# A change to a kernel

A Trainium2 kernel in Tile. Each change is traced through the code before it is run; then its result is given, and at the end why.

## The inputs

From the reference program:

~~~python
kernel_name = 'mk_macaron_d1_jaxref_r8_b676f5'
~~~

The reference program's inputs, by name, type and shape:

~~~text
L0_attn_x: float32 [8, 1024, 128]
L0_attn_W_q: float32 [512, 128]
L0_attn_W_k: float32 [512, 128]
L0_attn_W_v: float32 [128, 128]
L0_attn_W_alpha_w: float32 [512, 128]
L0_attn_W_alpha_b: float32 [512]
L0_attn_W_o: float32 [128, 128]
L0_ffn_q_node_w: float32 [15, 128]
L0_ffn_q_node_b: float32 [15]
L0_ffn_q_w1: float32 [16, 128, 64]
L0_ffn_q_b1: float32 [16, 64]
L0_ffn_q_w2: float32 [16, 64, 128]
L0_ffn_q_b2: float32 [16, 128]
L0_ffn_k_node_w: float32 [15, 128]
L0_ffn_k_node_b: float32 [15]
L0_ffn_k_w1: float32 [16, 128, 64]
L0_ffn_k_b1: float32 [16, 64]
L0_ffn_k_w2: float32 [16, 64, 128]
L0_ffn_k_b2: float32 [16, 128]
L0_ffn_v_node_w: float32 [15, 128]
L0_ffn_v_node_b: float32 [15]
L0_ffn_v_w1: float32 [16, 128, 64]
L0_ffn_v_b1: float32 [16, 64]
L0_ffn_v_w2: float32 [16, 64, 128]
L0_ffn_v_b2: float32 [16, 128]
~~~

## The kernel

This version passes the check below.

~~~python
import math
from contextlib import ExitStack
import concourse.bass as bass
import concourse.tile as tile
from concourse import mybir
from concourse.bass import ds
from concourse._compat import with_exitstack
F32 = mybir.dt.float32
F32R = mybir.dt.float32r
F16 = mybir.dt.float16
BF16 = mybir.dt.bfloat16
I32 = mybir.dt.int32
AF = mybir.ActivationFunctionType
ALU = mybir.AluOpType
AX = mybir.AxisListType
PSUM = bass.MemoryType.PSUM
DRAM = bass.MemoryType.DRAM
SYNC = mybir.DependencyInfo(mybir.DependencyClass.Sync, mybir.DependencyReason.DATA)
NOSYNC = mybir.DependencyInfo(mybir.DependencyClass.NoSync, mybir.DependencyReason.DATA)
PE = mybir.EngineType.PE
SP = mybir.EngineType.SP
P = 128
D = 128
S = 1024
TB = S // P
GB = 2
GT = GB * TB
NP = 3
NL = 16
HW = 64
NLP = NP * NL
NT = GT + NL - 1
NH = 8
DH = 64
EPS_LN = 1e-5
ONE_EPS = 1.0 + 1e-8
NEG = -3.0e38
MAGIC = 12582912.0
XS = 1024.0
WHY = "leaf numbers are clamped to 0..15 when they are computed"
C_ID, C_REQ, C_RM, C_LI, C_J, C_PB, C_TRI, C_PATH = 0, 128, 176, 224, 240, 241, 242, 370
NCON, NCONST = 242, 418
TRACE = []
@with_exitstack
def macaron(ctx: ExitStack, tc: tile.TileContext, a: dict, NB: int = 8):
    nc = tc.nc
    x_in, out = a["x"], a["out"]
    NG = NB // GB
    NTOK = NB * TB
    def pool(name, bufs, **kw):
        return ctx.enter_context(tc.tile_pool(name=name, bufs=bufs, **kw))
    cp = pool("const", 1)
    drp = pool("dram", 1, space=DRAM)
    nc.scalar.preload_act_table_set("natural_log_exp_and_others")
    x_sb = cp.tile([P, NTOK, D], F32, name="x_sb")
    xv = x_in.rearrange("b (t p) d -> p (b t) d", p=P)
    con = cp.tile([P, NCON], F32, name="con")
    nc.sync.dma_start(con, a["con"][:, :NCON])
    for b in range(NB):
        nc.scalar.dma_start(x_sb[:, b * TB : (b + 1) * TB, :], xv[:, b * TB : (b + 1) * TB, :])
    ident = con[:, C_ID : C_ID + P]
    tri = cp.tile([P, P], BF16, name="tri")
    path = cp.tile([NLP, NLP], BF16, name="path")
    with tc.tile_pool(name="prep0", bufs=1) as pp:
        tmp = pp.tile([P, NCONST - NCON], F32, name="tmp")
        nc.sync.dma_start(tmp, a["con"][:, NCON:])
        nc.vector.tensor_copy(tri, tmp[:, C_TRI - NCON : C_TRI - NCON + P])
        nc.vector.tensor_copy(path, tmp[:NLP, C_PATH - NCON : C_PATH - NCON + NLP])
    ones = cp.tile([P, P], BF16, name="ones")
    nc.vector.memset(ones, 1.0)
    req = con[:, C_REQ : C_REQ + NLP]
    rmask = con[:, C_RM : C_RM + NLP]
    epsc = cp.tile([P, 1], F32, name="epsc")
    nc.vector.memset(epsc, EPS_LN)
    nodew = cp.tile([P, NLP], F32, name="nodew")
    nodeb = cp.tile([NLP, 1], F32, name="nodeb")
    b1s = cp.tile([NLP, HW], F32, name="b1s")
    w2 = cp.tile([P, NLP * D], F32, name="w2")
    w1d = drp.tile([NLP * P, 2 * HW], F16, name="w1d")
    nc.sync.dma_start(nodew, a["nodew"])
    nc.sync.dma_start(nodeb, a["nodeb"])
    nc.sync.dma_start(b1s, a["b1"])
    nc.vector.memset(w2[HW:P, :], 0.0)
    nc.sync.dma_start(w2[: HW + 1, :], a["w2"])
    nc.vector.tensor_scalar_mul(nodew, nodew, 1.0 / XS)
    with tc.tile_pool(name="prep", bufs=1) as pp:
        w1 = pp.tile([P, NLP, HW], F32, name="w1")
        nc.sync.dma_start(w1, a["w1"].rearrange("l d h -> d l h"))
        amax = pp.tile([P, 1], F32, name="amax")
        nc.vector.tensor_reduce(amax, w1, AX.XY, ALU.max, apply_absolute_value=True)
        gmax = pp.tile([P, 1], F32, name="gmax")
        from concourse import bass_isa
        nc.gpsimd.partition_all_reduce(gmax, amax, P, bass_isa.ReduceOp.max)
        nc.vector.tensor_scalar_max(gmax, gmax, 2.0**-60)
        p2 = pp.tile([P, 1], F32, name="p2")
        nc.vector.tensor_scalar(p2.bitcast(I32), gmax.bitcast(I32), 0x7F800000, None, ALU.bitwise_and)
        sw = pp.tile([P, 1], F32, name="sw")
        nc.vector.reciprocal(sw, p2)
        nc.vector.tensor_scalar_mul(sw, sw, 2.0**14)
        w1s = pp.tile([P, NLP, HW], F32, name="w1s")
        nc.vector.tensor_scalar(w1s, w1, sw, None, ALU.mult)
        w1hl = pp.tile([P, NLP, 2, HW], F16, name="w1hl")
        nc.scalar.copy(w1hl[:, :, 0, :], w1s)
        nc.vector.tensor_tensor(w1hl[:, :, 1, :], w1s, w1hl[:, :, 0, :], ALU.subtract)
        nc.sync.dma_start(
            w1d.rearrange("(l p) f -> p l f", p=P), w1hl.rearrange("p l k h -> p l (k h)")
        )
        nc.vector.tensor_scalar(b1s, b1s, sw[:NLP], XS, ALU.mult, ALU.mult)
        isw = pp.tile([P, 1], F32, name="isw")
        nc.vector.tensor_scalar_mul(isw, p2, 2.0**-14 / XS)
        nc.vector.memset(isw[HW:P], 1.0)
        nc.vector.tensor_scalar(w2[:, : 2 * NL * D], w2[:, : 2 * NL * D], isw, None, ALU.mult)
        nc.vector.tensor_scalar(w2[:, 2 * NL * D :], w2[:, 2 * NL * D :], isw, 0.5, ALU.mult, ALU.mult)
    wqka = cp.tile([P, 3, 2, NH * DH], F32R, name="wqka")
    bal = cp.tile([P, NH * DH], F32R, name="bal")
    onel = cp.tile([P, P], F32R, name="onel")
    wv = cp.tile([P, 2, D], F32R, name="wv")
    wo = cp.tile([P, D], F32, name="wo")
    nc.sync.dma_start(wo, a["wo"])
    with tc.tile_pool(name="prep2", bufs=1) as pp:
        wf = pp.tile([P, 3, NH * DH], F32, name="wf")
        nc.sync.dma_start(wf, a["wqka"].rearrange("k d h -> d k h"))
        for k in range(3):
            nc.scalar.copy(wqka[:, k, 0, :], wf[:, k, :])
            nc.vector.tensor_tensor(wqka[:, k, 1, :], wf[:, k, :], wqka[:, k, 0, :].bitcast(F32), ALU.subtract)
        wvf = pp.tile([P, D], F32, name="wvf")
        nc.sync.dma_start(wvf, a["wv"])
        nc.scalar.copy(wv[:, 0, :], wvf)
        nc.vector.tensor_tensor(wv[:, 1, :], wvf, wv[:, 0, :].bitcast(F32), ALU.subtract)
        bf = pp.tile([P, NH * DH], F32, name="bf")
        nc.vector.memset(bf, 0.0)
        nc.sync.dma_start(bf[0:1, :], a["ba"])
        nc.sync.dma_start(bf[32:33, :], a["ba"])
        bh = pp.tile([P, NH * DH], F32R, name="bh")
        nc.vector.tensor_copy(bh, bf)
        nc.vector.tensor_copy(bal, bf)
        nc.vector.tensor_tensor(bal[32:64, :], bf[32:64, :], bh[32:64, :].bitcast(F32), ALU.subtract)
        of = pp.tile([P, P], F32, name="of")
        nc.vector.memset(of, 0.0)
        nc.vector.memset(of[0:1, :], 1.0)
        nc.vector.memset(of[32:33, :], 1.0)
        nc.vector.tensor_copy(onel, of)
    NSETS = 2
    xsd = [[drp.tile([NT * P, 2 * D], F16, name=f"xsd{s}{p}") for p in range(NP)] for s in range(NSETS)]
    ysd = [[drp.tile([NT * P, D], F32, name=f"ysd{s}{p}") for p in range(NP)] for s in range(NSETS)]
    zero = cp.tile([P, 2 * D], F16, name="zero")
    nc.vector.memset(zero, 0.0)
    for s in range(NSETS):
        for p in range(NP):
            nc.scalar.dma_start(
                xsd[s][p].rearrange("(t p) f -> p t f", p=P),
                zero[:, None, :].broadcast_to([P, NT, 2 * D]),
            )
    NHID = 4
    hid = [cp.tile([P, P], F32, name=f"hid{i}") for i in range(NHID)]
    for h in hid:
        nc.vector.memset(h, 0.0)
        nc.vector.memset(h[HW : HW + 1, :], 1.0)
    hid_n = [0]
    sm = pool("small", 4)
    lnp = pool("ln", 2)
    rtp = pool("route", 2)
    ffp = pool("ff", 2)
    wp = pool("w1", 8)
    ynp = pool("yn", 1)
    atp = pool("att", 1)
    at2 = pool("att2", 2)
    sbp = pool("stb", 1)
    sb2 = pool("stb2", 2)
    psS = pool("psS", 1, space=PSUM)
    psT = pool("psT", 2, space=PSUM)
    psM = pool("psM", 4, space=PSUM)
    def ln_stats(b, w):
        st = lnp.tile([P, TB, 6], F32, name=f"st{w}")
        mv = lnp.tile([P, TB, 2], F32, name=f"mv{w}")
        for i in range(TB):
            nc.vector.bn_stats(st[:, i, :], x_sb[:, b * TB + i, :])
            nc.vector.bn_aggr(mv[:, i, :], st[:, i, :])
        ve = lnp.tile([P, TB], F32, name=f"ve{w}")
        nc.vector.tensor_scalar_add(ve, mv[:, :, 1], EPS_LN)
        r = lnp.tile([P, TB], F32, name=f"r{w}")
        nc.scalar.activation(r, ve, AF.Ln)
        nc.scalar.activation(r, r, AF.Exp, scale=-0.5)
        t = lnp.tile([P, TB], F32, name=f"t{w}")
        for _ in range(2):
            nc.vector.tensor_tensor(t, r, r, ALU.mult)
            nc.vector.tensor_tensor(t, t, ve, ALU.mult)
            nc.vector.tensor_scalar(t, t, -0.5, 1.5, ALU.mult, ALU.add)
            nc.vector.tensor_tensor(r, r, t, ALU.mult)
        return mv, r
    sorted_, scatters = {}, {}
    def ffn_sort(g, st_):
        oh = rtp.tile([P, GT, NLP], BF16, name="oh")
        xhs = []
        for bi in range(GB):
            b = g * GB + bi
            mv, r = ln_stats(b, "s")
            rx = lnp.tile([P, TB], F32, name="rx")
            nc.vector.tensor_scalar_mul(rx, r, XS)
            xh = rtp.tile([P, TB, 2 * D], F16, name="xh")
            xhs.append(xh)
            cnt = psM.tile([P, TB, NLP], F32, name="cnt", tag="m")
            for hf in range(2):
                xs = lnp.tile([P, 4, D], F32, name="xs")
                for i in range(4):
                    t = hf * 4 + i
                    nc.vector.tensor_scalar(
                        xs[:, i, :], x_sb[:, b * TB + t, :], mv[:, t, 0:1], rx[:, t : t + 1], ALU.subtract, ALU.mult
                    )
                xhh = xh[:, hf * 4 : hf * 4 + 4, :]
                nc.scalar.copy(xhh[:, :, :D], xs)
                nc.vector.tensor_tensor(xhh[:, :, D:], xs, xhh[:, :, :D], ALU.subtract)
                pt = psM.tile([P, 4, P], F32, name="pt", tag="m")
                for i in range(4):
                    nc.tensor.transpose(pt[:, i, :], xs[:, i, :], ident)
                xT = lnp.tile([P, 4 * P], F32, name="xT", bufs=1)
                nc.scalar.copy(xT, pt)
                sc = psM.tile([NLP, 4 * P], F32, name="sc", tag="m")
                nc.tensor.matmul(sc, lhsT=nodew, rhs=xT, start=True, stop=True)
                bits = lnp.tile([NLP, 4, P], BF16, name="bits", bufs=1)
                nc.vector.tensor_scalar(bits, sc, nodeb, 0.0, ALU.add, ALU.is_ge)
                for i in range(4):
                    nc.tensor.matmul(cnt[:, hf * 4 + i, :], lhsT=bits[:, i, :], rhs=path, start=True, stop=True)
                yield
            nc.vector.tensor_tensor(
                oh[:, bi * TB : (bi + 1) * TB, :],
                cnt,
                req[:, None, :].broadcast_to([P, TB, NLP]),
                ALU.is_equal,
            )
        s8 = [rtp.tile([P, NLP], BF16, name=f"s8_{bi}") for bi in range(GB)]
        with nc.allow_low_precision("counts up to 8"):
            for bi in range(GB):
                nc.vector.tensor_reduce(
                    s8[bi], oh[:, bi * TB : (bi + 1) * TB, :].rearrange("p t l -> p l t"), AX.X, ALU.add
                )
        tot = psM.tile([P, NLP], F32, name="tot", tag="m")
        for bi in range(GB):
            nc.tensor.matmul(tot, lhsT=ones, rhs=s8[bi], start=(bi == 0), stop=(bi == GB - 1))
        nt = rtp.tile([P, NLP], F32, name="nt")
        nc.vector.tensor_scalar(nt, tot, 1.0 / P, (P - 1) / (2.0 * P), ALU.mult, ALU.add)
        nc.vector.tensor_scalar(nt, nt, MAGIC, None, ALU.add)
        nc.vector.tensor_scalar(nt, nt, MAGIC, None, ALU.subtract)
        end = rtp.tile([P, NLP], F32, name="end")
        nc.vector.tensor_tensor_scan(end, rmask, nt, 0.0, ALU.mult, ALU.add)
        base = rtp.tile([P, NLP], F32, name="base")
        nc.vector.tensor_tensor(base, end, nt, ALU.subtract)
        nc.vector.tensor_scalar(base, base, float(P), -1.0, ALU.mult, ALU.add)
        pos = rtp.tile([P, GT, NP], I32, name="pos", bufs=4)
        for bi in range(GB):
            ohb = oh[:, bi * TB : (bi + 1) * TB, :]
            cum = psM.tile([P, TB, NLP], F32, name="cum", tag="m")
            nc.tensor.matmul(cum, lhsT=tri, rhs=ohb, start=True, stop=False)
            for bj in range(bi):
                nc.tensor.matmul(
                    cum, lhsT=ones, rhs=s8[bj][:, None, :].broadcast_to([P, TB, NLP]), start=False, stop=False
                )
            for i in range(TB - 1):
                n = TB - 1 - i
                nc.tensor.matmul(
                    cum[:, i + 1 :, :],
                    lhsT=ones,
                    rhs=ohb[:, i : i + 1, :].broadcast_to([P, n, NLP]),
                    start=False,
                    stop=(n == 1),
                )
            w = rtp.tile([P, TB, NLP], F32, name="slot_w", bufs=1)
            nc.vector.tensor_tensor(w, cum, base[:, None, :].broadcast_to([P, TB, NLP]), ALU.add)
            nc.vector.tensor_tensor(w, w, ohb, ALU.mult)
            pf = rtp.tile([P, TB, NP], F32, name="pf")
            nc.vector.tensor_reduce(pf, w.rearrange("p t (k l) -> p t k l", l=NL), AX.X, ALU.add)
            nc.vector.tensor_copy(pos[:, bi * TB : (bi + 1) * TB, :], pf)
            yield
        NR = NP * 32
        le = rtp.tile([NR, NL], F32, name="le")
        for p in range(NP):
            q = slice(32 * p, 32 * p + 32)
            nc.vector.tensor_scalar(
                le[q], end[q, p * NL : (p + 1) * NL], con[q, C_J : C_J + 1], None, ALU.is_le
            )
        leaf = rtp.tile([NR, 1], F32, name="leaf")
        nc.vector.tensor_reduce(leaf, le, AX.X, ALU.add)
        nc.vector.tensor_scalar(leaf, leaf, float(NL - 1), con[:NR, C_PB : C_PB + 1], ALU.min, ALU.add)
        toh = rtp.tile([NR, NLP], F32, name="toh")
        nc.vector.tensor_scalar(toh, iota48[:NR], leaf, None, ALU.is_equal)
        pr = psM.tile([P, 3 * NR], F32, name="pr", tag="m")
        nc.tensor.transpose(pr[:NLP, :NR], toh, ident[:NR, :NR])
        tohT = rtp.tile([NLP, NR], F32, name="tohT")
        nc.vector.tensor_copy(tohT, pr[:NLP, :NR])
        nc.tensor.matmul(pr[:HW, NR : 2 * NR], lhsT=b1s, rhs=tohT, start=True, stop=True)
        b1c = rtp.tile([HW, NR], F32, name="b1c")
        nc.vector.tensor_copy(b1c, pr[:HW, NR : 2 * NR])
        nc.tensor.matmul(pr[:1, 2 * NR : 3 * NR], lhsT=leaf, rhs=ident[:NR, :NR], start=True, stop=True)
        lrow = rtp.tile([1, NR], I32, name="lrow")
        nc.vector.tensor_scalar_mul(lrow, pr[:1, 2 * NR : 3 * NR], float(P))
        sorted_[g] = (pos, b1c, lrow)
        yield
        for p in range(NP):
            sc = []
            for i in range(GT):
                ins = nc.gpsimd.indirect_dma_start(
                    out=xsd[st_][p],
                    out_offset=bass.IndirectOffsetOnAxis(ap=pos[:, i, p : p + 1], axis=0),
                    in_=xhs[i // TB][:, i % TB, :],
                    in_offset=None,
                )
                if i > 1:
                    tc.declare_no_dep(ins.ins, sc[-1], reason="distinct rows")
                    tc.add_manual_dep(ins.ins, sc[0].name, NOSYNC, reason="scatter order")
                sc.append(ins.ins)
            scatters[g, p] = sc
            yield
    iota48 = cp.tile([P, NLP], F32, name="iota48")
    for p in range(NP):
        nc.vector.tensor_scalar_add(iota48[:, p * NL : (p + 1) * NL], con[:, C_LI : C_LI + NL], float(p * NL))
    def ffn_tiles(g, st_):
        pos, b1c, lrow = sorted_[g]
        XC = 8
        def load(p, c0):
            nx = min(XC, NT - c0)
            xt = ffp.tile([P, 2, XC * P], F16, name="xt")
            for k in range(2):
                ld = nc.sync.dma_start_transpose(
                    xt[:, k, : nx * P], xsd[st_][p][c0 * P : (c0 + nx) * P, k * D : (k + 1) * D]
                )
                for ins in scatters[g, p]:
                    tc.add_manual_dep(ld.ins, ins.name, SYNC, reason="sorted rows")
            return xt
        def leaves(p, j0, nq, engine):
            col = 32 * p + j0
            return nc.values_load_multi_w_load_instructions(
                lrow[0:1, col : col + nq],
                engines=[engine],
                min_val=0,
                max_val=(NLP - 1) * P,
                skip_runtime_bounds_check_because=WHY,
            )[1]
        def layer1(p, j0, nq, xt, q0):
            vs = leaves(p, j0, nq, SP)
            p1 = psM.tile([HW, 4, P], F32, name="p1", tag="m")
            for j in range(nq):
                w = wp.tile([P, 2 * HW], F16, name="w")
                nc.sync.dma_start(w, w1d[ds(vs[j], P), :])
                s = slice((q0 + j) * P, (q0 + j + 1) * P)
                nc.tensor.matmul(p1[:, j, :], lhsT=w[:, :HW], rhs=xt[:, 0, s], start=True, stop=False)
                nc.tensor.matmul(p1[:, j, :], lhsT=w[:, :HW], rhs=xt[:, 1, s], start=False, stop=False)
                nc.tensor.matmul(p1[:, j, :], lhsT=w[:, HW:], rhs=xt[:, 0, s], start=False, stop=True)
            return p1
        def layer2(p, j0, nq, p1):
            vp = leaves(p, j0, nq, PE)
            p2 = psM.tile([P, 4, D], F32, name="p2", tag="m")
            for j in range(nq):
                h = hid[hid_n[0] % NHID]
                hid_n[0] += 1
                col = 32 * p + j0 + j
                nc.scalar.activation(h[:HW, :], p1[:, j, :], AF.Relu, bias=b1c[:, col : col + 1])
                nc.tensor.matmul(p2[:, j, :], lhsT=h, rhs=w2[:, ds(vp[j], D)], start=True, stop=True)
            y = ffp.tile([P, 4, D], F32, name="y")
            nc.scalar.copy(y[:, :nq, :], p2[:, :nq, :])
            nc.scalar.dma_start(
                ysd[st_][p][j0 * P : (j0 + nq) * P, :].rearrange("(t p) f -> p t f", p=P), y[:, :nq, :]
            )
        before = None
        for p in range(NP):
            for c0 in range(0, NT, XC):
                xt = load(p, c0)
                for q0 in range(0, min(XC, NT - c0), 4):
                    j0 = c0 + q0
                    nq = min(4, NT - j0)
                    p1 = layer1(p, j0, nq, xt, q0)
                    if before:
                        layer2(*before)
                    before = (p, j0, nq, p1)
                    yield
        layer2(*before)
    def ffn_gather(p, bi, st_, pos):
        yn = ynp.tile([P, TB, D], F32, name=f"yn{p}", bufs=2 if p == 2 else 1)
        for i in range(TB):
            nc.gpsimd.indirect_dma_start(
                out=yn[:, i, :],
                out_offset=None,
                in_=ysd[st_][p],
                in_offset=bass.IndirectOffsetOnAxis(ap=pos[:, bi * TB + i, p : p + 1], axis=0),
            )
        return yn
    def attention(b, store):
        g, bi = divmod(b, GB)
        pos = sorted_[g][0]
        yq, yk, yv = [ffn_gather(p, bi, g % NSETS, pos) for p in range(NP)]
        yield
        qk = []
        for nm, y, sc in (("q", yq, 1.0 / math.sqrt(D)), ("k", yk, None)):
            th = atp.tile([P, S], F32R, name=f"{nm}h")
            tl = atp.tile([P, S], F32R, name=f"{nm}l")
            for hf in range(2):
                pt = psT.tile([P, 4, P], F32, name="ptq", tag="pt")
                for i in range(4):
                    nc.tensor.transpose(pt[:, i, :], y[:, hf * 4 + i, :], ident)
                s = slice(hf * 512, hf * 512 + 512)
                ptf = pt.rearrange("p t d -> p (t d)")
                if sc is None:
                    nc.scalar.copy(th[:, s], ptf)
                    nc.vector.tensor_tensor(tl[:, s], ptf, th[:, s].bitcast(F32), ALU.subtract)
                else:
                    nc.scalar.mul(th[:, s], ptf, sc)
                    nc.vector.scalar_tensor_tensor(
                        tl[:, s], ptf, sc, th[:, s].bitcast(F32), ALU.mult, ALU.subtract
                    )
            qk.append((th, tl))
        yield
        (qh, ql), (kh, kl) = qk
        def scores(i):
            qs = slice(i * P, (i + 1) * P)
            sc = psS.tile([P, S], F32, name="sc_s")
            for hf in range(2):
                ks = slice(hf * 512, hf * 512 + 512)
                for n, (l, r) in enumerate(((qh, kh), (qh, kl), (ql, kh))):
                    nc.tensor.matmul(sc[:, ks], lhsT=l[:, qs], rhs=r[:, ks], start=(n == 0), stop=(n == 2))
            return sc
        sc = scores(0)
        for i in range(TB):
            mx = sm.tile([P, 1], F32, name="mx")
            nc.vector.tensor_reduce(mx, sc, AX.X, ALU.max, negate=True)
            pe = at2.tile([P, S], F32, name="pe", bufs=1)
            rs = sm.tile([P, 1], F32, name="rs")
            nc.scalar.activation(pe, sc, AF.Exp, bias=mx, accum_out=rs)
            ri = sm.tile([P, 1], F32, name="ri")
            nc.vector.reciprocal(ri, rs)
            if i + 1 < TB:
                sc = scores(i + 1)
            pTs = []
            for hf in range(2):
                pT = at2.tile([P, 4, P], F32, name="pT")
                pTs.append(pT)
                pt = psT.tile([P, 4, P], F32, name="ptp", tag="pt")
                for j in range(4):
                    c = hf * 4 + j
                    nc.tensor.transpose(pt[:, j, :], pe[:, c * P : (c + 1) * P], ident)
                nc.scalar.copy(pT, pt)
            o = psT.tile([P, D], F32, name="o", tag="pt")
            for c in range(TB):
                nc.tensor.matmul(o, lhsT=pTs[c // 4][:, c % 4, :], rhs=yv[:, c, :], start=(c == 0), stop=(c == TB - 1))
            xt = x_sb[:, b * TB + i, :]
            nc.vector.scalar_tensor_tensor(xt, o, ri, xt, ALU.mult, ALU.add)
            yield
        if store:
            nc.sync.dma_start(
                out[b].rearrange("(t p) d -> p t d", p=P), x_sb[:, b * TB : (b + 1) * TB, :]
            )
    gd = drp.tile([NB * NH, S], F32, name="gd")
    HS = S // 2
    NR = GB * NH
    half = {}
    def mixer_rows(g, hf, bi, vps, ws):
        stats, vl = half[g]["stats"], half[g]["vl"]
        b = g * GB + bi
        vp, w = vps[bi], ws[bi]
        mv, r = stats[bi]
        t0 = hf * 4
        xs = lnp.tile([P, 4, D], F32, name="xs")
        for i in range(4):
            nc.vector.tensor_scalar(
                xs[:, i, :],
                x_sb[:, b * TB + t0 + i, :],
                mv[:, t0 + i, 0:1],
                r[:, t0 + i : t0 + i + 1],
                ALU.subtract,
                ALU.mult,
            )
        pt = psM.tile([P, 4, P], F32, name="pt", tag="m")
        for i in range(4):
            nc.tensor.transpose(pt[:, i, :], xs[:, i, :], ident)
        ptf = pt.rearrange("p t d -> p (t d)")
        hh = sb2.tile([P, 4 * P], F32R, name="hh")
        nc.scalar.copy(hh, ptf)
        hl = sb2.tile([P, 4 * P], F32R, name="hl")
        nc.vector.tensor_tensor(hl, ptf, hh.bitcast(F32), ALU.subtract)
        pv = psM.tile([P, 4 * P], F32, name="pv", tag="m")
        nc.tensor.matmul(pv, lhsT=wv[:, 0, :], rhs=hh, start=True, stop=False)
        nc.tensor.matmul(pv, lhsT=wv[:, 0, :], rhs=hl, start=False, stop=False)
        nc.tensor.matmul(pv, lhsT=wv[:, 1, :], rhs=hh, start=False, stop=True)
        nc.vector.tensor_scalar(vp, pv, 0.0, 2e-8, ALU.is_ge, ALU.mult)
        nc.vector.scalar_tensor_tensor(vp, vp, -1e-8, pv, ALU.add, ALU.add)
        nc.vector.tensor_tensor(w[:, 1:], vp[:, : HS - 1], vp[:, 1:], ALU.subtract)
        if hf == 0:
            nc.vector.memset(w[:, 0:1], 0.0)
            nc.vector.tensor_copy(vl[:, bi : bi + 1], vp[:, HS - 1 :])
        else:
            nc.vector.tensor_tensor(w[:, 0:1], vl[:, bi : bi + 1], vp[:, 0:1], ALU.subtract)
        return hh, hl
    def mixer_front(g, hf):
        if hf == 0:
            half[g] = dict(stats=[ln_stats(g * GB + bi, "m") for bi in range(GB)])
            half[g]["vl"] = sb2.tile([P, GB], F32, name="vl")
        ab = sb2.tile([P, 4, 64], F32, name="ab")
        nc.gpsimd.memset(ab, 0.0)
        vps = [sb2.tile([P, HS], F32, name=f"vp{bi}") for bi in range(GB)]
        ws = [sb2.tile([P, HS], F32, name=f"w{bi}") for bi in range(GB)]
        half[g, hf] = ab, vps, ws
        nxt = mixer_rows(g, hf, 0, vps, ws)
        for bi in range(GB):
            hh, hl = nxt
            for i in range(4):
                ts_ = slice(i * P, (i + 1) * P)
                pss = []
                for k in range(3):
                    pk = psM.tile([P, NH * DH], F32, name=f"pk{k}", tag="m")
                    nc.tensor.matmul(pk, lhsT=hh[:, ts_], rhs=wqka[:, k, 0, :], start=True, stop=False)
                    nc.tensor.matmul(pk, lhsT=hh[:, ts_], rhs=wqka[:, k, 1, :], start=False, stop=False)
                    nc.tensor.matmul(pk, lhsT=hl[:, ts_], rhs=wqka[:, k, 0, :], start=False, stop=(k < 2))
                    if k == 2:
                        nc.tensor.matmul(pk, lhsT=onel, rhs=bal, start=False, stop=True)
                    pss.append(pk)
                kk = sb2.tile([P, NH * DH], F32, name="kk")
                nc.scalar.copy(kk, pss[1])
                nc.vector.tensor_tensor(kk, pss[0], kk, ALU.mult)
                nc.vector.tensor_reduce(
                    ab[:, i, 32 + bi * NH : 32 + (bi + 1) * NH],
                    kk.rearrange("p (h d) -> p h d", d=DH),
                    AX.X,
                    ALU.add,
                )
                e = sb2.tile([P, NH * DH], F32, name="e")
                rl = sb2.tile([P, NH * DH], F32, name="rl", tag="kk")
                nc.scalar.activation(e, pss[2], AF.Abs)
                nc.scalar.activation(rl, pss[2], AF.Relu)
                nc.scalar.activation(e, e, AF.Exp, scale=-1.0)
                nc.scalar.activation(e, e, AF.Ln, bias=1.0)
                nc.vector.tensor_tensor(e, rl, e, ALU.add)
                nc.vector.tensor_reduce(
                    ab[:, i, bi * NH : (bi + 1) * NH],
                    e.rearrange("p (h d) -> p h d", d=DH),
                    AX.X,
                    ALU.add,
                )
                if i == 1 and bi + 1 < GB:
                    nxt = mixer_rows(g, hf, bi + 1, vps, ws)
                yield
    def mixer_back(g, hf):
        ab, vps, ws = half[g, hf]
        hs = slice(hf * HS, (hf + 1) * HS)
        pt = psM.tile([64, 4, P], F32, name="pab", tag="m")
        for i in range(4):
            nc.tensor.transpose(pt[:, i, :], ab[:, i, :], ident)
        ar = sbp.tile([NR, HS], F32, name="ar")
        br = sbp.tile([NR, HS], F32, name="br")
        nc.scalar.mul(ar, pt[:NR].rearrange("p t d -> p (t d)"), -1.0)
        nc.scalar.mul(br, pt[32 : 32 + NR].rearrange("p t d -> p (t d)"), DH**-0.5)
        if hf == 0:
            half[g]["dl"] = sb2.tile([P, GB * NH], F32, name="dl")
            half[g]["mR"] = sb2.tile([NR, 2], F32, name="mR")
            nc.vector.memset(half[g]["mR"][:, 0:1], NEG)
            nc.vector.memset(half[g]["mR"][:, 1:2], 0.0)
        dl, mR = half[g]["dl"], half[g]["mR"]
        m = R = sbp.tile([NR, HS + 1], F32, name="m")
        nc.vector.tensor_copy(m[:, 0:1], mR[:, 0:1])
        nc.vector.tensor_tensor_scan(m[:, 1:], ar, br, mR[:, 0:1], ALU.add, ALU.max)
        nc.vector.tensor_tensor(ar, ar, m[:, :HS], ALU.add)
        nc.vector.tensor_tensor(ar, ar, m[:, 1:], ALU.subtract)
        nc.vector.tensor_tensor(br, br, m[:, 1:], ALU.subtract)
        nc.scalar.activation(ar, ar, AF.Exp)
        nc.scalar.activation(br, br, AF.Exp)
        nc.vector.tensor_copy(mR[:, 0:1], m[:, HS:])
        nc.vector.tensor_copy(R[:, 0:1], mR[:, 1:2])
        nc.vector.tensor_tensor_scan(R[:, 1:], ar, br, mR[:, 1:2], ALU.mult, ALU.add)
        nc.vector.tensor_copy(mR[:, 1:2], R[:, HS:])
        nc.vector.reciprocal(br, R[:, 1:])
        nc.vector.scalar_tensor_tensor(ar, ar, ONE_EPS, R[:, :HS], ALU.mult, ALU.mult)
        nc.vector.tensor_tensor(ar, ar, br, ALU.mult)
        nc.sync.dma_start(gd[g * NR : (g + 1) * NR, hs], ar)
        yield
        for bi in range(GB):
            b = g * GB + bi
            acc = vps[bi]
            for h in range(NH):
                r = g * NR + bi * NH + h
                gb = sb2.tile([P, HS], F32, name="gb", bufs=4)
                nc.sync.dma_start(gb, gd[r : r + 1, hs].broadcast_to([P, HS]))
                last = dl[:, bi * NH + h : bi * NH + h + 1]
                nc.vector.tensor_tensor_scan(gb, ws[bi], gb, 0.0 if hf == 0 else last, ALU.add, ALU.mult)
                if hf == 0:
                    nc.scalar.copy(last, gb[:, HS - 1 :])
                if h == 0:
                    nc.vector.scalar_tensor_tensor(acc, acc, float(NH), gb, ALU.mult, ALU.add)
                elif h == 1:
                    odd = gb
                elif h % 2:
                    nc.gpsimd.tensor_tensor(odd, odd, gb, ALU.add)
                else:
                    nc.vector.tensor_tensor(acc, acc, gb, ALU.add)
                if h == NH - 1:
                    nc.vector.tensor_tensor(acc, acc, odd, ALU.add)
                if h % 2:
                    yield
            po = psM.tile([P, 4, D], F32, name="po", tag="m")
            for i in range(4):
                nc.tensor.matmul(po[:, i, :], lhsT=acc[:, i * P : (i + 1) * P], rhs=wo, start=True, stop=True)
            xt = x_sb[:, b * TB + hf * 4 : b * TB + hf * 4 + 4, :]
            nc.vector.tensor_tensor(xt, po, xt, ALU.add)
    def chain(*gens):
        for g in gens:
            yield from g
    def att(g, last):
        for bi in range(GB):
            yield from attention(g * GB + bi, last)
    def mark(name):
        TRACE.append((len(nc.cur_bb.bb.instructions), name))
    def together(parts):
        todo = []
        for n, (name, a0, a1, count, gen) in enumerate(parts):
            todo += [(a0 + (a1 - a0) * (k + 0.5) / count, n, k == count - 1) for k in range(count)]
        for _, n, end in sorted(todo):
            name, gen = parts[n][0], parts[n][4]
            mark(name)
            next(gen, None)
            if end and next(gen, 0) != 0:
                raise ValueError(f"{name} has more steps than planned")
    plan = []
    for g in range(NG):
        st = g % NSETS
        plan += [
            (f"S{g}", g, g + 1, 11, ffn_sort(g, st)),
            (f"F{g}", g + 1, g + 2, 25, ffn_tiles(g, st)),
            (f"T{g}", g + 2, g + 3, 21, att(g, False)),
            (f"X{g}", g + 3, g + 3.5, 9, mixer_front(g, 0)),
            (f"X{g}", g + 3.5, g + 4, 9, mixer_front(g, 1)),
            (f"Y{g}", g + 3.5, g + 4, 10, mixer_back(g, 0)),
            (f"Y{g}", g + 4, g + 4.5, 10, mixer_back(g, 1)),
            (f"S{g}'", g + 4.5, g + 5.2, 11, ffn_sort(g, st)),
            (f"F{g}'", g + 5.2, g + 6.2, 25, ffn_tiles(g, st)),
            (f"T{g}'", g + 6.2, g + 7.2, 21, att(g, True)),
        ]
    together(plan)
def _constants():
    import numpy as np
    c = np.zeros((P, NCONST), np.float32)
    c[:, C_ID : C_ID + P] = np.eye(P)
    c[:, C_TRI : C_TRI + P] = np.triu(np.ones((P, P)))
    for l in range(NL):
        n = 0
        need = 0
        for depth in range(4):
            bit = (l >> (3 - depth)) & 1
            for p in range(NP):
                c[p * NL + n, C_PATH + p * NL + l] = 1.0 if bit else -1.0
            need += bit
            n = 2 * n + 1 + bit
        for p in range(NP):
            c[:, C_REQ + p * NL + l] = need
    c[:, C_RM : C_RM + NLP] = 1.0
    c[:, C_RM : C_RM + NLP : NL] = 0.0
    c[:, C_LI : C_LI + NL] = np.arange(NL)
    c[:, C_J] = np.arange(P) % 32
    c[:, C_PB] = np.minimum(np.arange(P) // 32, NP - 1) * NL
    return c
def _lay_out(i):
    import numpy as np
    f = {k: np.asarray(v) for k, v in i.items()}
    pre = ["L0_ffn_q_", "L0_ffn_k_", "L0_ffn_v_"]
    def cat(name):
        return np.concatenate([f[p + name] for p in pre], 0)
    nw = np.zeros((NP, NL, D), np.float32)
    nb = np.zeros((NP, NL, 1), np.float32)
    for k, p in enumerate(pre):
        nw[k, : NL - 1] = f[p + "node_w"]
        nb[k, : NL - 1, 0] = f[p + "node_b"]
    w2b = np.concatenate([cat("w2"), cat("b2")[:, None, :]], 1)
    arrays = {
        "x": f["L0_attn_x"],
        "con": _constants(),
        "nodew": nw.reshape(NLP, D).T,
        "nodeb": nb.reshape(NLP, 1),
        "w1": cat("w1"),
        "b1": cat("b1"),
        "w2": w2b.transpose(1, 0, 2).reshape(HW + 1, NLP * D),
        "wqka": np.stack([f["L0_attn_W_q"].T, f["L0_attn_W_k"].T, f["L0_attn_W_alpha_w"].T]),
        "ba": f["L0_attn_W_alpha_b"].reshape(1, NH * DH),
        "wv": f["L0_attn_W_v"].T,
        "wo": f["L0_attn_W_o"].T,
    }
    return {k: np.ascontiguousarray(v) for k, v in arrays.items()}
def kernel(**inputs):
    import concourse.bacc as bacc
    from concourse.bass_utils import run_bass_kernel_spmd
    nc = bacc.Bacc("TRN2", target_bir_lowering=False, num_devices=1)
    arrays = _lay_out(inputs)
    aps = {
        k: nc.dram_tensor(f"in_{k}", v.shape, mybir.dt.from_np(v.dtype), kind="ExternalInput").ap()
        for k, v in arrays.items()
    }
    shape = arrays["x"].shape
    aps["out"] = nc.dram_tensor("out_x", shape, F32, kind="ExternalOutput").ap()
    with tile.TileContext(nc) as tc:
        macaron(tc, aps, NB=shape[0])
    r = run_bass_kernel_spmd(nc, [{f"in_{k}": v for k, v in arrays.items()}], core_ids=[0])
    return r.results[0]["out_x"]
~~~

## The check

Each version is built for the chip and then run in the instruction-level simulator with its race detector on. The run must end, and the outputs must be finite and agree with the reference within bounds. A version can fail by a data race, a semaphore race, a deadlock, NaN or inf, wrong values, a read of memory that it has not written, or a refusal by the build. The simulator fills memory that was never written with NaN and refuses most reads of bytes that still belong to an earlier tile. Tile gives a tile its slot at its first write; tiles of one tag take their slots in the order in which the code first writes them, while other ready work may be reordered; a deadlock over slots is found when the kernel is built. The race detector takes semaphore waits and drains, with what follows from them, as order. Queue order serves between TensorE's matmuls and transposes, except in the row-tile case below; on another engine it does not order a compute instruction's write after an earlier compute instruction's read, whatever the distance. It also counts as data races, when nothing orders them, two engines on one PSUM bank and 32-partition quadrant, reads included; two matmuls from different row tiles of one tiling mode into one bank and quadrant; and two Pool instructions in which different Q7 cores both read or both write the same 16 partitions, the cores being counted from each operand's start partition. A wait on an engine's compute instruction covers its earlier compute instructions. Most reads of SBUF or PSUM bytes last written under another tensor's name are refused, padding included.

## Change 1, to the kernel above

~~~diff
--- before.py
+++ after.py
@@ -41,6 +41,9 @@
 C_ID, C_REQ, C_RM, C_LI, C_J, C_PB, C_TRI, C_PATH = 0, 128, 176, 224, 240, 241, 242, 370
 NCON, NCONST = 242, 418
 TRACE = []
+TCARGS = dict(schedule_with_timeline_sim=True)
+GBUF = 3
+HB = 1
 @with_exitstack
 def macaron(ctx: ExitStack, tc: tile.TileContext, a: dict, NB: int = 8):
     nc = tc.nc
@@ -421,7 +424,7 @@
         for i in range(TB):
             mx = sm.tile([P, 1], F32, name="mx")
             nc.vector.tensor_reduce(mx, sc, AX.X, ALU.max, negate=True)
-            pe = at2.tile([P, S], F32, name="pe", bufs=1)
+            pe = at2.tile([P, S], F32, name="pe")
             rs = sm.tile([P, 1], F32, name="rs")
             nc.scalar.activation(pe, sc, AF.Exp, bias=mx, accum_out=rs)
             ri = sm.tile([P, 1], F32, name="ri")
@@ -471,9 +474,9 @@
         for i in range(4):
             nc.tensor.transpose(pt[:, i, :], xs[:, i, :], ident)
         ptf = pt.rearrange("p t d -> p (t d)")
-        hh = sb2.tile([P, 4 * P], F32R, name="hh")
+        hh = sbp.tile([P, 4 * P], F32R, name="hh", bufs=HB)
         nc.scalar.copy(hh, ptf)
-        hl = sb2.tile([P, 4 * P], F32R, name="hl")
+        hl = sbp.tile([P, 4 * P], F32R, name="hl", bufs=HB)
         nc.vector.tensor_tensor(hl, ptf, hh.bitcast(F32), ALU.subtract)
         pv = psM.tile([P, 4 * P], F32, name="pv", tag="m")
         nc.tensor.matmul(pv, lhsT=wv[:, 0, :], rhs=hh, start=True, stop=False)
@@ -502,15 +505,15 @@
             hh, hl = nxt
             for i in range(4):
                 ts_ = slice(i * P, (i + 1) * P)
-                pss = []
-                for k in range(3):
+                pss = {}
+                for k in (1, 2, 0):
                     pk = psM.tile([P, NH * DH], F32, name=f"pk{k}", tag="m")
                     nc.tensor.matmul(pk, lhsT=hh[:, ts_], rhs=wqka[:, k, 0, :], start=True, stop=False)
                     nc.tensor.matmul(pk, lhsT=hh[:, ts_], rhs=wqka[:, k, 1, :], start=False, stop=False)
                     nc.tensor.matmul(pk, lhsT=hl[:, ts_], rhs=wqka[:, k, 0, :], start=False, stop=(k < 2))
                     if k == 2:
                         nc.tensor.matmul(pk, lhsT=onel, rhs=bal, start=False, stop=True)
-                    pss.append(pk)
+                    pss[k] = pk
                 kk = sb2.tile([P, NH * DH], F32, name="kk")
                 nc.scalar.copy(kk, pss[1])
                 nc.vector.tensor_tensor(kk, pss[0], kk, ALU.mult)
@@ -574,7 +577,7 @@
             acc = vps[bi]
             for h in range(NH):
                 r = g * NR + bi * NH + h
-                gb = sb2.tile([P, HS], F32, name="gb", bufs=4)
+                gb = sb2.tile([P, HS], F32, name="gb", bufs=GBUF)
                 nc.sync.dma_start(gb, gd[r : r + 1, hs].broadcast_to([P, HS]))
                 last = dl[:, bi * NH + h : bi * NH + h + 1]
                 nc.vector.tensor_tensor_scan(gb, ws[bi], gb, 0.0 if hf == 0 else last, ALU.add, ALU.mult)
@@ -582,14 +585,8 @@
                     nc.scalar.copy(last, gb[:, HS - 1 :])
                 if h == 0:
                     nc.vector.scalar_tensor_tensor(acc, acc, float(NH), gb, ALU.mult, ALU.add)
-                elif h == 1:
-                    odd = gb
-                elif h % 2:
-                    nc.gpsimd.tensor_tensor(odd, odd, gb, ALU.add)
                 else:
                     nc.vector.tensor_tensor(acc, acc, gb, ALU.add)
-                if h == NH - 1:
-                    nc.vector.tensor_tensor(acc, acc, odd, ALU.add)
                 if h % 2:
                     yield
             po = psM.tile([P, 4, D], F32, name="po", tag="m")
~~~

### Trace

1. The hunks in order.
   - Module constants: `TCARGS`, `GBUF = 3` and `HB = 1` are added. `TCARGS` is not read in the printed code.
   - `attention`: `pe` loses `bufs=1` and takes the `at2` default of 2. It is `[128, 1024]` F32, 4096 bytes per partition per slot.
   - `mixer_rows`: `hh` and `hl` move from `sb2` (2 slots) to `sbp` with `bufs=HB`, so 1 slot each, 2048 bytes per partition.
   - `mixer_front`: `pss` becomes a dict and `k` runs 1, 2, 0. This touches the first-write order within PSUM tag `m` (`psM`, 4 slots).
   - `mixer_back`: `gb` goes from 4 slots to 3, 2048 bytes each.
   - `mixer_back`: the `odd` accumulator, its GpSimd add and the closing Vector add go away. Heads 1 to 7 all add into `acc` on VectorE.

2. Space. `pe` adds 4096 bytes. `hh` gives back 2048, `hl` gives back 2048 and `gb` gives back 2048. The net is 4096 - 6144 = -2048 bytes per partition, so SBUF shrinks against a version that fitted. PSUM is unchanged at `psS` 2 banks, `psT` 2 and `psM` 4, which is 8. Space is closed.

3. `pe`. It is written by `nc.scalar.activation(pe, sc, AF.Exp, bias=mx, accum_out=rs)` and read by the eight transposes of the same trip. With two slots, trip i=0 takes slot 0, i=1 slot 1, and i=2 reuses slot 0 after the transposes of i=0. Its readers all precede the next `pe` write in code, so even one slot sufficed. Closed by the `nc.tensor.transpose(pt[:, j, :], pe[...], ident)` loop, which ends inside the trip.

4. The `k` order. Are all indices defined, and is the bias matmul still last in its group? For k=1 the third matmul has `stop=(k < 2)`, true. For k=2 it has stop false, and `lhsT=onel, rhs=bal, ..., stop=True` follows. For k=0 stop is true. Each `pk` is a full bank of 512 fp32, so each `start=True` clears only its own bank. The readers use `pss[1]`, `pss[0]` and `pss[2]`, all filled. The names `pk1`, `pk2`, `pk0` share tag `m`, three live at once in four slots. No reader of one needs a fifth tile: `kk` needs `pk1` and `pk0`, `e` and `rl` need `pk2`. Values are the same as before.

5. `gb` with three slots. For h=0 the DMA writes `gb`, the scan overwrites it, `last` copies from it when hf is 0, and `scalar_tensor_tensor(acc, ...)` reads it. For h=1 the read is `tensor_tensor(acc, acc, gb, ALU.add)`. Head 3 takes the slot of head 0, whose readers are all earlier in code. For h=7 the last reader is again that add. No `gb` now lives past its own head, since `odd = gb` is gone, so three slots hold without a cycle.

6. Sum after the removal. `acc` = 8·vp + g0 at h=0, then + g1 through + g7. Formerly the even heads went to `acc` and the odd ones to `odd`, joined at h=7. The sums differ by fp32 rounding order only. No remaining line reads `odd`. The `acc` adds are all `nc.vector` writes ordered by Tile's dependencies on one tile. Closed.

7. `hh` and `hl` with one slot. In `mixer_front`, `nxt = mixer_rows(g, hf, 0, vps, ws)` makes hh0 and hl0. The loop for bi=0 reads them:
   - i=0: `lhsT=hh[:, ts_]` and `lhsT=hl[:, ts_]` over columns 0..127.
   - i=1: the same over columns 128..255, then `if i == 1 and bi + 1 < GB:` holds (1 < 2), and `nxt = mixer_rows(g, hf, bi + 1, vps, ws)` makes hh1 and hl1.
   - i=2 and i=3: `hh` is still hh0, since `hh, hl = nxt` runs only at the top of bi=1. Columns 256..511 of hh0 and hl0 are read here.
   
   So hh1's first write, `nc.scalar.copy(hh, ptf)`, stands in the code before the last readers of hh0. Tile's release of hh0 depends on all its accessors, those of i=2 and i=3 included, so hh1 gets the only slot after them.

8. Can the matmuls of i=2 and i=3 simply be scheduled ahead of hh1's write? They are otherwise ready work, hold nothing from hh1, and reordering is allowed. Their destinations decide it. The tag `m` tiles around this point, in code order within this generator, are:
   - i=1: pk1, pk2, pk0
   - `mixer_rows` for bi=1: `pt`, then `pv`
   - i=2: pk1, pk2, pk0
   - i=3: pk1, pk2, pk0

   Tiles from other generators may fall between after the `yield`, but these keep their relative order. The first write of `pv` is `nc.tensor.matmul(pv, lhsT=wv[:, 0, :], rhs=hh, start=True, stop=False)`, and its `hh` is hh1. Tiles of one tag are first written in code order, so pk1 of i=2 cannot receive its slot before `pv` has been first written.

9. The chain:
   - first write of pk1 at i=2 comes after the first write of `pv` (tag `m` order);
   - first write of `pv` comes after `nc.scalar.copy(hh, ptf)` into hh1 (data);
   - that copy comes after the release of hh0 (one slot);
   - the release of hh0 comes after the matmuls of i=2, which write pk1 of i=2.

   This is a closed cycle. The same holds for `hl`, whose next copy is read by the second `pv` matmul. With two slots, hh1 took the free slot and the third link did not exist, so the earlier version escapes.

10. Does any spare slot break the cycle? `psM` has 4, but the block is order, not capacity. `sbp` has a default of 1 and `bufs=HB` is 1. `hh` and `hl` are different tags, so neither lends the other a slot. The step runs for every X part: g=0, hf=0 is the first trip and already meets it at its second step, since `GB = 2` always.

11. Ranking. Hunks other than `hh`/`hl` close. The one-slot `hh` forms a dependency cycle that does not vary with the schedule, and slot deadlocks are found during the build, before any value or race can be seen. The forecast is a deadlock over the single `hh` slot and the tag `m` order, in the first `mixer_front`.

Verdict before the run: it deadlocks (chance of passing: 4 in 100).

### Result

The version deadlocked.

~~~text
DeadlockException: Deadlock detected!
Tile ab_7943 (needed by I-7944, InstMemset from kernel.py::499) is waiting for a slot of tag 'ab' (without tag= or offset=, a tile's tag is its name) of pool 'stb2' (bufs=2); all of that tag's slots are held by ab_4807, ab_6329.
Tile mR_12263 (needed by I-12264, InstMemset from kernel.py::555) is waiting for a slot of tag 'mR' (without tag= or offset=, a tile's tag is its name) of pool 'stb2' (bufs=2); all of that tag's slots are held by mR_6310, mR_9311.
Tile w_5299 (needed by I-5300, InstDMACopy from kernel.py::346) is waiting for a slot of tag 'w' (without tag= or offset=, a tile's tag is its name) of pool 'w1' (bufs=8); all of that tag's slots are held by w_5064, w_5069, w_5074, w_5079, w_5207, w_5212, w_5217, w_5222.
Tile xt_5538 (needed by I-5539, InstDmaTransposeAnt from kernel.py::326) is waiting for a slot of tag 'xt' (without tag= or offset=, a tile's tag is its name) of pool 'ff' (bufs=2); all of that tag's slots are held by xt_5051, xt_5286.
Tile hh_5038 (needed by I-5039, InstTensorCopy from kernel.py::478) is waiting for a slot of tag 'hh' (without tag= or offset=, a tile's tag is its name) of pool 'stb' (bufs=1); all of that tag's slots are held by hh_4823.
Tile xs_5737 (needed by I-5738, InstTensorScalarPtr from kernel.py::210) is waiting for a slot of tag 'xs' (without tag= or offset=, a tile's tag is its name) of pool 'ln' (bufs=2); all of that tag's slots are held by xs_5150, xs_5491.
Tile mvm_7879 (needed by I-7881, InstBNStatsAggregate from kernel.py::181) is waiting for a slot of tag 'mvm' (without tag= or offset=, a tile's tag is its name) of pool 'ln' (bufs=2); all of that tag's slots are held by mvm_4743, mvm_4775.
If the tiles on a line above must be live at the same time, raise bufs= for their tag or give some of them another tag.
  line 690, in kernel: with tile.TileContext(nc) as tc:
~~~

## Trying a fix

Steps 7 to 9 found this fault. The message's `hh_5038`, needed by I-5039, waits on the single `stb` slot held by `hh_4823`: steps 7 to 9's second and first `hh`. The `ab`, `mR`, `w`, `xt`, `xs` and `mvm` lines are likely work stalled behind it. A repair must issue the next `mixer_rows` after trip 3's reads.

~~~diff
--- before.py
+++ after.py
@@ -537,5 +537,5 @@
                     ALU.add,
                 )
-                if i == 1 and bi + 1 < GB:
+                if i == 3 and bi + 1 < GB:
                     nxt = mixer_rows(g, hf, bi + 1, vps, ws)
                 yield
~~~

All twelve matmul groups that read the old `hh` and `hl` now precede the next `mixer_rows`, so the release no longer waits on a later tag `m` tile. `HB = 1`, the `k` order and the space total stay. The step count also stays, since the call precedes the same yield. With one `p1` and one `cnt` held, two `m` slots still serve the pk tiles. The remaining risk is a hidden slot cycle, or the new rounding order of `acc` reaching a routing threshold. Chance of passing: 88 in 100.

The patched version passed the check.

The run confirms that building the next `hh` after trip 3 lets the version pass; no hunk was tested alone, and the patched version was not run on a chip. The patch cures the fault, keeps `HB = 1`, and gives up issuing the next `mixer_rows` ahead of trips 2 and 3. "A repair must issue the next `mixer_rows` after trip 3's reads" is false: a second slot each, `HB = 2`, breaks step 9's third link too, though it takes 4096 more bytes per partition. The count of twelve groups takes in only the `pk` groups; the `pv` group of `mixer_rows` reads the old `hh` and `hl` as well, and it also stands before the next call.

## Why change 1 failed

The rule is that a slot is freed only after all accessors of its tile, while tiles of one tag are first written in code order. It comes from the check's description and the trace. That the tag `m` order is the closing link is likely, as the message prints no line for `m`. Before the change, two slots of `sb2` protected the early call of `mixer_rows`.

On a chip. The build stops while the instructions are being ordered, so no program exists and nothing reaches a chip.

The trace in hindsight. The forecast of the trace was right, and steps 7 to 9 decided it. One remark is false: step 9 says that the same cycle holds for `hl`. The first write of `pv` reads `wv` and `hh`, and `hl` enters with the second `pv` matmul, so the tag `m` order alone does not make the `pk` tiles of i=2 wait for the new `hl`. The message has no line for `hl`, whose write reads the new `hh` and so was not yet ready. The patched version moves both writes behind the old reads, so its run does not test `hl` alone. Step 10's remark that the block is order, not capacity, stays likely. The space count of step 2 is right. The hunks of steps 3 to 6 stand unchanged in the patched version, and its pass agrees with their closures.

To carry over. When a tile produced ahead for the next round drops to one slot, check whether the old tile is still read after the new one's first write, and whether those readers first write tiles that come, in the order of one tag, after a tile whose first write needs the new one.
